# A change to a kernel

A Trainium2 kernel in raw Bass. Each change is traced through the code before it is run; then its result is given, and at the end why.

## The inputs

From the reference program:

~~~python
kernel_name = 'mk_gnn_resnorm_d1_gnn_r8_1e477b'
_drawn_inputs = setup_inputs
def setup_inputs(seed: int=0):
    np.random.seed(seed)
    _w = jnp.asarray
    def _rec_inputs():
        import jax
        import jax.numpy as jnp
        _gk = jax.random.key(seed)
        x = -8.776e-05 + 1 * jax.random.normal(jax.random.fold_in(_gk, 1), (1250, 512), jnp.float32)
        _s = jax.random.randint(jax.random.fold_in(_gk, 2), (10000,), 0, 1250, jnp.int32)
        _d = jax.random.randint(jax.random.fold_in(_gk, 3), (10000,), 0, 1250, jnp.int32)
        _loop = jnp.arange(1250, dtype=jnp.int32)
        src = jnp.concatenate([_s, _d, _loop])
        dst = jnp.concatenate([_d, _s, _loop])
        _o = jnp.argsort(dst, stable=True)
        src = src[_o]
        dst = dst[_o]
        return (x, src, dst)
    x, src, dst = _rec_inputs()
    def _L0_gnn_setup():
        import jax, jax.numpy as jnp
        import numpy as np
        N_NODES = 1250
        IN_F = 512
        OUT_F = 512
        N_EDGES = 20000
        GRID_SIZE = 5
        SPLINE_ORDER = 3
        ALPHA = 0.2
        def _grid():
            step = 2.0 / GRID_SIZE
            return jnp.arange(-SPLINE_ORDER, GRID_SIZE + SPLINE_ORDER + 1, dtype=jnp.float32) * step - 1.0
        def _b_splines(x, grid):
            x = x[..., None]
            bases = ((x >= grid[:-1]) & (x < grid[1:])).astype(x.dtype)
            for p in range(1, SPLINE_ORDER + 1):
                left = (x - grid[:-(p + 1)]) / (grid[p:-1] - grid[:-(p + 1)]) * bases[..., :-1]
                right = (grid[p + 1:] - x) / (grid[p + 1:] - grid[1:-p]) * bases[..., 1:]
                bases = left + right
            return bases
        key = jax.random.key(seed)
        k1, k2, k3, k4, k5, k6 = jax.random.split(key, 6)
        h = jax.random.normal(k1, (N_NODES, IN_F), dtype=jnp.float32)
        edge_index = jax.random.randint(k2, (2, N_EDGES), 0, N_NODES, dtype=jnp.int64)
        xav = float(np.sqrt(2.0 / (IN_F + OUT_F))) * 1.414
        W = jax.random.normal(k3, (IN_F, OUT_F), dtype=jnp.float32) * xav
        a = jax.random.normal(k4, (2 * OUT_F, 1), dtype=jnp.float32) * float(np.sqrt(2.0 / (2 * OUT_F + 1)))
        base_w = jax.random.normal(k5, (OUT_F, IN_F), dtype=jnp.float32) * xav
        n_coef = GRID_SIZE + SPLINE_ORDER
        spline_w = jax.random.normal(k6, (OUT_F, IN_F, n_coef), dtype=jnp.float32) * 0.1
        return {'h': h, 'W': W, 'a': a, 'base_w': base_w, 'spline_w': spline_w, 'edge_index': edge_index}
    _L0_gnn_all = _L0_gnn_setup()
    _L0_gnn_in = {k: v for k, v in _L0_gnn_all.items() if k in ('W', 'a', 'base_w', 'spline_w')}
    del _L0_gnn_all
    return {'x': x, 'src': src, 'dst': dst, 'L0_gnn_W': _L0_gnn_in['W'], 'L0_gnn_a': _L0_gnn_in['a'], 'L0_gnn_base_w': _L0_gnn_in['base_w'], 'L0_gnn_spline_w': _L0_gnn_in['spline_w']}
def setup_inputs(seed=0):
    import zlib
    import numpy as np
    out = dict(_drawn_inputs(seed))
    spreads = {}
    factors = {}
    for name, (base, spread) in spreads.items():
        noise = np.random.default_rng([zlib.crc32(name.encode()), seed]).standard_normal(out[name].shape)
        drawn = base * np.exp(spread * noise) if base else spread * noise
        out[name] = jnp.asarray(drawn.astype(out[name].dtype))
    for name, factor in factors.items():
        out[name] = (out[name] * factor).astype(out[name].dtype)
    return out
~~~

## The kernel

This version passes the check below. Parts that the changes do not touch are left out, as marked.

~~~python
import math
from contextlib import ExitStack
import concourse.bass as bass
from concourse import mybir
N = 1250
F = 512
NC = 168
NBLK = NC // 2
NCP = 176
NT = 10
RP = 1280
LASTP = N - 128 * (NT - 1)
DW = 50
ND = N // DW
CW = DW * NT
LW = 32
LND = RP // LW
MV = LW * NT
TB = 8
NB = NC // TB
NV = NC - 1
NOWHERE = 1255
RB = 4
BY_SCALAR = 2
PLAIN = (0, 1)
SINGLE = PLAIN + (BY_SCALAR, NB - 2, NB - 1)
LANES = 8
MID, PER_TILE, PER_BATCH = 45, 75, 602
WIDE, NARROW = 158.0, 90.0
STEP, HALFWAY = 75.25, (NC - 1) / 2
def reach(t):
    return WIDE - (WIDE - NARROW) * ((t - HALFWAY) / HALFWAY) ** 2
def groups():
    found, b = [], 0
    while b < NB:
        n = 1 if b in SINGLE or b + 1 in SINGLE else 2
        found.append((b, n))
        b += n
    return found
GROUPS = groups()
NG = len(GROUPS)
IN_LANES = [b not in PLAIN + (BY_SCALAR,) for b, _ in GROUPS]
GROUP_OF = [g for g, (_, n) in enumerate(GROUPS) for _ in range(n)]
def reach_of(g):
    b, n = GROUPS[g]
    most = max(reach(t) + 1 for t in range(TB * b, TB * (b + n)))
    step = LANES if IN_LANES[g] else 2
    return step * math.ceil(most / step)
REACH = [reach_of(g) for g in GROUP_OF]
def middle(t):
    return MID + PER_BATCH * (t // TB) + PER_TILE * (t % TB)
def stretches(t):
    lo, hi = max(middle(t) - REACH[t // TB], 0), min(middle(t) + REACH[t // TB], ND * CW)
    return [(w, max(lo, CW * w), min(hi, CW * w + CW)) for w in range(lo // CW, (hi - 1) // CW + 1)]
FIRST_TILE = [min(t for t in range(NV) if w in [p[0] for p in stretches(t)]) for w in range(ND)]
LAST_TILE = [max(t for t in range(NV) if w in [p[0] for p in stretches(t)]) for w in range(ND)]
FIRST_OF = [next(p[1] for p in stretches(FIRST_TILE[w]) if p[0] == w) for w in range(ND)]
def reached(t, w):
    return max((hi for u in range(t) for v, lo, hi in stretches(u) if v == w), default=CW * w)
def parts_of(t):
    parts = []
    for w, lo, hi in stretches(t):
        old = min(max(reached(t, w), lo), hi) if t > FIRST_TILE[w] else lo
        parts += [(w, a, b) for a, b in ((lo, old), (old, hi)) if a < b]
    return parts
NP = 8
RINGED = (3, 5, 7, 9, 11, 13)
SLOT = 5120
HALF, NEXT, BEGUN = 512, 880, 180
FIRST_ROWS = (0, 256, 768, N)
ALU = mybir.AluOpType
ACT = mybir.ActivationFunctionType
AX = mybir.AxisListType
F32 = mybir.dt.float32
F16 = mybir.dt.float16
BF16 = mybir.dt.bfloat16
F32R = mybir.dt.float32r
I32 = mybir.dt.int32
U16 = mybir.dt.uint16
F8 = mybir.dt.float8e4
BIG = 1.0e30
SLOPE = 0.2
EPS = 1e-5
CLAMPED = "the table of ranges is clamped on the chip before it is loaded"
SETUP = {n: k + 1 for k, n in enumerate(
    ["im", "mid", "tile", "im8", "lane", "nought", "id0", "ident", "rest", "xpad", "bigb", "wpad", "half", "eps", "down", "up"]
    + [f"bias{p}" for p in range(2 * NP + 1)] + ["lplace", "limits"])}
def build(nc, x, xT, edges, dstN, WT, a2, baseT, splT, out):
    with ExitStack() as ctx:
        def sb(name, shape, dt=F32):
            return ctx.enter_context(nc.sbuf_tensor(name, shape, dt))
        def sem(name):
            return ctx.enter_context(nc.semaphore(name))
        PS = ctx.enter_context(nc.psum_tensor("PS", [128, 8, 512], F32))
        ident = sb("ident", [128, 128])
        im = sb("im", [128, MV], F16)
        one_still = sb("one_still", [128, 1, 128], BF16)
        one_moving = sb("one_moving", [128, 1, MV], BF16)
        mk = sb("mk", [128, NCP, 2], F16)
        mk_by = sb("mk_by", [128, TB])
        off = sb("off", [128, TB // 2, 2 * REACH[BY_SCALAR]], F16)
        lane = sb("lane", [128, LANES])
        im8 = sb("im8", [128, MV // LANES], F16)
        lk = sb("lk", [128, NCP, 2], F16)
        kk = sb("kk", [128, 1, 2], F16)
        mm = sb("mm", [128, 2, 2], I32)
        lplace = sb("lplace", [128, LND, 2])
        r_size = sb("r_size", [1, 5], U16)
        tile_of = sb("tile_of", [128, 2])
        bound = sb("bound", [128, 2, 2])
        bend = sb("bend", [128, 2, 2])
        outside = sb("outside", [128, 3, 2])
        block_of = sb("block_of", [128, 2, 2], I32)
        way = sb("way", [128, 2, 2])
        ends = sb("ends", [128, 4, 2])
        most = sb("most", [8, 1])
        limit = sb("limit", [1, 5, 4])
        turns = sb("turns", [1, 2])
        half = sb("half", [128, 1])
        av = sb("av", [128, 4, 2])
        wa = sb("wa", [128, 4, 2])
        bias = sb("bias", [128, 2 * NP + 2])
        s_part = sb("s_part", [128, NT])
        tmax = sb("tmax", [128, NT])
        top = sb("top", [128, LW + 2])
        sm = sb("sm", [128, 3, NT])
        gentle = sb("gentle", [128, N])
        den = sb("den", [128, 2, NT])
        den0 = sb("den0", [128, 4])
        st = sb("st", [128, 5, 6])
        mv = sb("mv", [128, 5, 2])
        sd = sb("sd", [128, 5])
        nb = sb("nb", [128, 5])
        eps = sb("eps", [128, 1])
        arena = sb("arena", [128, 39 * SLOT // 4])
        base = nc.sbuf_base - 39 * SLOT
        def at(name, slot, shape, dt=F32, off=0):
            return nc.alloc_sbuf_tensor_at(name, shape, dt, offset=base + slot * SLOT + off)
        xh = at("xh", 0, [128, NT, F], F32R)
        trow = at("trow", 4, [128, RP])
        t_row = nc.dram_tensor("t_row", (2, RP), F32)
        C = at("C", 5, [128, NT, RP], U16)
        Z = at("Z", 10, [128, NT, RP], BF16)
        xt0 = at("xt0", 19, [128, 4, RP])
        oh = [at(f"oh{k}", 23 + k, [128, TB, MV], BF16) for k in range(len(PLAIN))]
        oh_by = at("oh_by", 18, [128, TB, MV], BF16)
        oh8 = [at(f"oh8{k}", 23 + k, [128, 2 * TB, MV], F8) for k in range(RB)]
        still = [at(f"still{k}", slot, [128, 2 * TB, 128], BF16) for k, slot in enumerate((27, 28, 37, 38))]
        nought = at("nought", 28, [128, HALF], BF16, 4096)
        xl = at("xl", 15, [128, NT, F], F32R)
        xt = at("xt", 19, [128, 4, RP])
        ph = at("ph", 23, [128, 3, NT, 128], F32R)
        pl = at("pl", 26, [128, 3, NT, 128], F32R)
        yr = at("yr", 29, [128, 2, F])
        W4 = 4 * F * 2
        R = 23 * SLOT
        scrap = at("scrap", 0, [128, RP], BF16, R + 11 * W4 + 2048)
        ex = at("ex", 33, [128, 3, RP])
        wt = at("wt", 29, [128, 4, F])
        ei = at("ei", 31, [128, 2, NCP], I32)
        et = at("et", 31, [128, 2, NCP], I32, 1408)
        mid = at("mid", 31, [128, NCP], F32, 2816)
        dn = at("dn", 33, [128, 2, 128], I32)
        hit = [at(f"hit{k}", 34 + k, [128, 2 * TB, MV // LANES], F16) for k in range(2)]
        pat8 = at("pat8", 34, [128, NCP, LANES], F8, 1280)
        gk = at("gk", 35, [128, NCP, 2], F16, 1280)
        mi = at("mi", 31, [128, NCP], I32, 3520)
        ln = at("ln", 31, [128, NCP], I32, 4224)
        gi = at("gi", 34, [128, NCP], I32, 2688)
        war = at("war", 33, [128, 128], F32, 2048)
        strow = at("strow", 32, [128, 2, 384])
        left_col, left_sq, left_in, reach_col = (at(f"left{k}", 36, [128, NCP], F32, 704 * k) for k in range(4))
        left_key = at("left_key", 36, [128, NCP, 2], F32, 2816)
        NSR, NWS, NWR, NLR = 3, 3, 3, 3
        v_at = (12, 13, 14), (10, 11, 8), (5, 6, 7)
        vset = [[at(f"v{s}{k}", slot, [128, RP]) for k, slot in enumerate(v_at[s])] for s in range(3)]
        s_at = (33, 35), (4, 9), (34, 36)
        sh, sl = ([at(f"s{j}{k}", s_at[k][j], [128, RP], F32R) for k in range(NSR)] for j in range(2))
        w_at = (37 * SLOT + 2048, R + 8 * W4 + 2048, R)
        wh = [at(f"wh{k}", 0, [128, 2, F], F32R, o) for k, o in enumerate(w_at)]
        wring = [at(f"wring{k}", 0, [128, 2, F], F32, o + W4) for k, o in enumerate(w_at)]
        l_at = [R + 10 * W4 + 2048, R + 11 * W4 + 2048] + [R + k * W4 for k in range(2, 8)] + [
            k * W4 for k in range(5)] + [15 * SLOT, 15 * SLOT + W4]
        wl = [at(f"wl{k}", 0, [128, 2, F], F32R, o) for k, o in enumerate(l_at)]
        xr = at("xr", 17, [128, 5, F])
        s_edge, s_dn, s_w, s_xt, s_xh, s_xr, s_out = (sem(f"s_{n}") for n in (
            "edge", "dn", "w", "xt", "xh", "xr", "out"))
        s_xa = [sem(f"s_xa{i}") for i in range(2)]
        s_wr = [sem(f"s_wr{i}") for i in range(NWR)]
        s_wh = [sem(f"s_wh{i}") for i in range(NWS)]
        s_tline = sem("s_tline")
        s_setup = sem("s_setup")
        (s_reach, s_bits, s_col, s_mk, s_bound, s_left, s_tab, s_mi, s_ln, s_table, s_hit, s_mv, s_head, s_ovk, s_ovm, s_ovs, s_ova, s_ovz, s_marked, s_early, s_near, s_touch, s_first, s_next, s_begun, s_late, s_tmax, s_small, s_z, s_p, s_two, s_den, s_rden, s_plo,
         s_a3, s_b3, s_spl, s_slo, s_wlo, s_res, s_bns, s_bna, s_rstd, s_nb, s_fin) = (
            sem(f"v_{n}") for n in (
                "reach", "bits", "col", "mk", "bound", "left", "tab", "mi", "ln", "table", "hit", "mv", "head", "ovk", "ovm", "ovs", "ova", "ovz", "marked", "early", "near", "touch", "first", "next", "begun", "late", "tmax", "small", "z", "p", "two", "den", "rden", "plo",
                "a3", "b3", "spl", "slo", "wlo", "res", "bns", "bna", "rstd", "nb", "fin"))
        (s_lk, s_gk, s_by_mk, s_off, s_by, s_sq, s_neg, s_war, s_wa, s_srow, s_trow, s_scol, s_cnt, s_hole, s_gentle, s_ex, s_phi, s_ya, s_ev, s_abs, s_q2, s_a2,
         s_silu, s_shi, s_root, s_fina, s_flat) = (sem(f"a_{n}") for n in (
             "lk", "gk", "by_mk", "off", "by", "sq", "neg", "war", "wa", "srow", "trow", "scol", "cnt", "hole", "gentle", "ex", "phi", "ya", "ev", "abs", "q2", "a2",
             "silu", "shi", "root", "fina", "flat"))
        (s_rt, s_war_p, s_wa_p, s_sr, s_sc, s_tb, s_ct, s_ovp, s_t, s_agg, s_back, s_unit, s_tile, s_again) = (
            sem(f"t_{n}") for n in (
                "rt", "war", "wa", "sr", "sc", "tb", "ct", "ovp", "t", "agg", "back", "unit", "tile", "again"))
        units = [(g, h, q) for g in range(2) for h in range(2) for q in range(NP + 1)]
        NU = len(units)
        HU = NU // 2
        ring = [u for u in range(NU) if u % HU in RINGED]
        kept = [v for v in range(HU) if v not in RINGED]
        spl = [u for u in range(NU) if units[u][2]]
        sq6, sq2 = (1 / 6) ** 0.5, 0.5 ** 0.5
        GR, G0 = (N - 5 * 128, 5 * 128), (0, N - 5 * 128)
        TURNED = GR[0] - 128
        TCH = ((0, 384), (384, 768), (768, 1024), (1024, RP))
        LOADS_AT = 9
        NEGATIVE_AT = {7 + k: k for k in range(NT)}
        ADDED = (0, 4, NT - 3)
        TAKEN = [(w, 2) for w in range(0, 22, 2)] + [(22, 1), (23, 1), (24, 1)]
        MARKED, NEAR = 20, 2
        TABLE = 19
        def done(b):
            return min(TB * b + TB, NV)
        def taken(w):
            return next(k + 1 for k, (v, n) in enumerate(TAKEN) if v <= w < v + n)
        def within(v, lo, hi):
            return nc.s_assert_within(v, lo, hi, skip_runtime_bounds_check_because=CLAMPED)
        def loaded(e, table, lo, hi, least, most):
            _, v = nc.values_load_multi_w_load_instructions(
                table[0:1, lo:hi], engines=[e.engine], min_val=least, max_val=most,
                skip_runtime_bounds_check_because=CLAMPED)
            return [within(t, least, most) for t in v]
        def pieces(j):
            return tuple(zip(FIRST_ROWS, FIRST_ROWS[1:])) if j == 0 else ((0, N),)
        def upto(j, p=0):
            return p + 1 if j == 0 else j + 3
        def blocks(j, p):
            return ((0, 2), (2, 6), (6, NT))[p] if j == 0 else (0, NT)
        def upto_low(j, p=0):
            return p + 1 if j == 0 else j + 2
        def blocks_added(j, p):
            return ((0, ADDED[1]), (ADDED[1], NT))[p] if j == 0 else (0, NT)
        def blocks_low(j, p):
            return ((2, 6), (6, NT + 2))[p] if j == 0 else (0, NT)
        def places(j, a, b):
            return (place(j, a), place(j, a) + b - a) if j == 0 else (a, b)
        def smalls(j):
            return 3 * j
        def ps_t(j):
            return PS[:, 0:5, :].rearrange("p b c -> p (b c)")[:, RP * (j % 2):RP * (j % 2) + RP]
        def place(j, k):
            return (k + (2 * (j % 2) if j else NT - 2)) % NT
        def nodes(w):
            if w < 4:
                return 128 * w, min(128 * w + 128, TURNED)
            n = TURNED if w == 4 else G0[1] + 128 * (w - 5)
            return n, n + 128
        def out_bank(w):
            return 2 + w % 2 if w < 4 else w % 8
        RESTS, FLAT_AT, AGAIN_AT = 3, (HU + 1, HU + 2), (HU, HU + 2)
        def low(u):
            v = u % HU
            return wl[len(kept) + ring.index(u) % NLR if v in RINGED else kept.index(v)]
        def split_low(u):
            return u < HU or u % HU in RINGED
        def lows(u):
            return sum(split_low(k) for k in range(u + 1))
        def w_source(u):
            g, h, q = units[u]
            t = baseT if q == 0 else splT[q - 1]
            return t[256 * h:256 * h + 256, :].rearrange("(c p) o -> p c o", p=128)
        full = [u for u in range(NU) if split_low(u)]
        def w_full(u):
            return full.index(u) % NWR
        def unit_used(u):
            if u % HU == HU - 1:
                return s_tile, 5 * (u // HU + 1)
            return s_unit, u + 1 - u // HU
        def bufs(u):
            return [t[:, :].rearrange("p (a r) -> p a r", a=2)[:, :, 0:GR[units[u][0]]] for t in vset[u % 3]]
        def parts(b, u):
            return whole_parts(b, u)[:, :, 0:GR[units[u][0]]]
        def whole_parts(b, u):
            return b[(u + 2) % NSR][:, :].rearrange("p (a r) -> p a r", a=2)
        block = ctx.enter_context(nc.Block())
        @block.sync
        def _(e):
            e.dma_start(ei[:, :, :], edges).then_inc(s_edge, 16)
            e.dma_start(dn[0:NBLK, :, :], dstN.rearrange("b (j e) -> b j e", j=2)).then_inc(s_dn, 16)
            e.dma_start(wt[:, :, :], WT.rearrange("(c p) i -> p c i", p=128)).then_inc(s_w, 16)
            e.dma_start(av[:, :, :], a2.rearrange("(c p) i -> p c i", p=128)).then_inc(s_w, 16)
            e.dma_start(xt0[:, :, 0:N], xT.rearrange("(c p) r -> p c r", p=128)).then_inc(s_xt, 16)
            e.wait_ge(s_srow, 2)
            for k, (lo, hi) in enumerate(TCH):
                e.dma_start(t_row[:, lo:hi].unsqueeze(0), strow[32 * k + 1:32 * k + 2, :, 0:hi - lo]).then_inc(s_tline, 16)
            e.wait_ge(s_tline, 64)
            e.dma_start(trow[:, :], t_row[0:1, :].partition_broadcast(128)).then_inc(s_trow, 16)
            e.dma_start(gentle[:, :], t_row[1:2, 0:N].partition_broadcast(128)).then_inc(s_gentle, 16)
            def weights(j):
                u = full[j]
                if j == 0:
                    e.wait_ge(s_agg, 1)
                elif j == 2:
                    e.wait_ge(s_agg, NT)
                elif j == 3:
                    e.wait_ge(s_wr[2 % NWR], 16 * (2 // NWR + 1))
                    e.wait_ge(s_wh[2 % NWS], 16 * (2 // NWS + 1))
                if j >= NWR:
                    e.wait_ge(s_wlo, j - NWR + 1)
                e.dma_start(wring[j % NWR][:, :, :], w_source(u)).then_inc(s_wr[j % NWR], 16)
            def residual_rows(g):
                if g == 0:
                    e.dma_start(xr[:, 0:4, :], x[0:512, :].rearrange("(w p) i -> p w i", p=128)).then_inc(s_xr, 16)
                    e.dma_start(xr[:, 4, :], x[TURNED:GR[0], :]).then_inc(s_xr, 16)
                else:
                    e.wait_ge(s_out, 16 * 5)
                    e.dma_start(xr[:, :, :], x[G0[1]:N, :].rearrange("(w p) i -> p w i", p=128)).then_inc(s_xr, 16)
            def store(w):
                n0, n1 = nodes(w)
                if w == NT - 1:
                    for k in range(2):
                        c = slice(F // 2 * k, F // 2 * k + F // 2)
                        e.wait_ge(s_fin, 6 + k)
                        e.dma_start(out[n0:n1, c], xr[:, w % 5, c]).then_inc(s_out, 16)
                    return
                if 5 <= w < NT - 1:
                    e.wait_ge(s_fina, w - 4)
                else:
                    e.wait_ge(s_fin, w + 1 if w < 5 else 6)
                e.dma_start(out[n0:n1, :], xr[0:n1 - n0, w % 5, :]).then_inc(s_out, 16)
            for u in range(3):
                weights(u)
            for u in range(1, NU + 1):
                if u + 2 in full and u + 2 >= 3:
                    weights(full.index(u + 2))
                if u == 6:
                    residual_rows(0)
                if 5 < u - HU - RESTS <= 10:
                    store(u - HU - RESTS - 6)
                if u == HU + RESTS + 11:
                    residual_rows(1)
            for w in range(5, NT):
                store(w)
            e.wait_ge(s_out, 16 * NT + 16)
        @block.gpsimd
        def _(e):
            e.iota(im[:, :], [[1, MV]], base=-MV // 2, channel_multiplier=0,
                   allow_small_or_imprecise_dtypes=True).then_inc(s_setup, 1)
            e.iota(mid[:, :], [[PER_BATCH, NCP // TB], [PER_TILE, TB]], base=MID, channel_multiplier=0,
                   allow_small_or_imprecise_dtypes=True).then_inc(s_setup, 1)
            e.iota(tile_of[:, :], [[1, 2]], base=0, channel_multiplier=2,
                   allow_small_or_imprecise_dtypes=True).then_inc(s_setup, 1)
            e.iota(im8[:, :], [[LANES, MV // LANES]], base=-MV // 2, channel_multiplier=0,
                   allow_small_or_imprecise_dtypes=True).then_inc(s_setup, 1)
            e.iota(lane[:, :], [[1, LANES]], base=0, channel_multiplier=0,
                   allow_small_or_imprecise_dtypes=True).then_inc(s_setup, 1)
            e.memset(nought[:, :], 0.0).then_inc(s_setup, 1)
            e.memset(ident[:, :], 0.0).then_inc(s_setup, 1)
            e.wait_ge(s_setup, SETUP["id0"])
            e.affine_select(out=ident[:, :], in_=ident[:, :], compare_op=ALU.not_equal, fill=1.0, base=0,
                            pattern=[[-1, 128]], channel_multiplier=1).then_inc(s_setup, 1)
            e.memset(xh[:, NT - 1, :].bitcast(F32), 0.0).then_inc(s_setup, 1)
            e.memset(xt0[:, :, N:RP], 0.0).then_inc(s_setup, 1)
            e.memset(bias[:, 2 * NP + 1:2 * NP + 2], BIG).then_inc(s_setup, 1)
            e.memset(ex[:, 0:3, N:RP], 0.0).then_inc(s_setup, 1)
            e.memset(half[:, :], 0.5).then_inc(s_setup, 1)
            e.memset(eps[:, :], EPS).then_inc(s_setup, 1)
            e.iota(way[:, 0, :], [[-1, 2]], base=NC, channel_multiplier=-2,
                   allow_small_or_imprecise_dtypes=True).then_inc(s_setup, 1)
            e.iota(way[:, 1, :], [[1, 2]], base=1, channel_multiplier=2,
                   allow_small_or_imprecise_dtypes=True).then_inc(s_setup, 1)
            for p in range(NP):
                e.memset(bias[:, p:p + 1], 5.5 - (p + 2)).then_inc(s_setup, 1)
            for p in range(NP):
                e.memset(bias[:, NP + p:NP + p + 1], 0.5 ** 0.5 * (5.5 - (p + 2))).then_inc(s_setup, 1)
            e.memset(bias[:, 2 * NP:2 * NP + 1], 2.0 * (1 / 6) ** 0.5).then_inc(s_setup, 1)
            e.iota(lplace[:, :, :], [[MV, LND], [0, 2]], base=MV // 2, channel_multiplier=0,
                   allow_small_or_imprecise_dtypes=True).then_inc(s_setup, 1)
            for k in range(4):
                e.memset(limit[:, 1, k:k + 1], (-1.0, 1.0, -1.0, 1.0)[k])
# ... lines 380 to 402 left out
        def _(e):
            def moving(g):
                b, h = GROUPS[g][0], REACH[GROUPS[g][0]]
                if g == 0:
                    e.wait_ge(s_mk, 1)
                e.tensor_tensor(
                    oh[g][:, :, 0:2 * h].rearrange("p k (m b) -> p k m b", b=2),
                    im[:, MV // 2 - h:MV // 2 + h].rearrange("p (m b) -> p m b", b=2).unsqueeze(1)
                    .broadcast_to([128, TB, h, 2]),
                    mk[:, TB * b:TB * b + TB, :].unsqueeze(2).broadcast_to([128, TB, h, 2]), ALU.is_equal).then_inc(s_mv, 1)
# ... lines 413 to 423 left out
            def lane_table(table, key):
                e.wait_ge(s_setup, SETUP["lane"])
                e.wait_ge(s_ln, 2)
                e.tensor_tensor(table[:, :, :], lane[:, :].unsqueeze(1).broadcast_to([128, NCP, LANES]),
                                key[:, :].unsqueeze(2).broadcast_to([128, NCP, LANES]), ALU.is_equal, saturate=False
                                ).then_inc(s_table, 1)
            def lanes(g):
                b, n = GROUPS[g]
                k, m, q = TB * n, 2 * REACH[b] // LANES, LANES // 4
                if sum(IN_LANES[0:g + 1]) == 1:
                    e.wait_ge(s_table, 1)
                e.wait_ge(s_hit, sum(IN_LANES[0:g + 1]))
                e.tensor_tensor(
                    oh8[g % RB][:, 0:k, 0:LANES * m].bitcast(I32).rearrange("p k (m b) -> p k m b", b=q),
                    hit[g % 2][:, 0:k, 0:m].unsqueeze(3).broadcast_to([128, k, m, q]),
                    pat8[:, TB * b:TB * b + k, :].bitcast(I32).unsqueeze(2).broadcast_to([128, k, m, q]), ALU.mult).then_inc(s_mv, 1)
            def places_of(k):
                return im[:, MV // 2:MV // 2 + 128].rearrange("p (m b) -> p m b", b=2).unsqueeze(1).broadcast_to(
                    [128, k, 64, 2])
            def one_hot_still(g):
                b, n = GROUPS[g]
                k = TB * n
                if g >= RB:
                    e.wait_ge(s_ct, done(sum(GROUPS[g - RB]) - 1))
                e.tensor_tensor(still[g % RB][:, 0:k, :].rearrange("p k (m b) -> p k m b", b=2), places_of(k),
                                lk[:, TB * b:TB * b + k, :].unsqueeze(2).broadcast_to([128, k, 64, 2]), ALU.is_equal
                                ).then_inc(s_head, 1)
# ... lines 451 to 482 left out
            def least_and_most():
                e.wait_ge(s_dn, 16)
                e.tensor_reduce(mm[0:NBLK, 0, :], dn[0:NBLK, :, :], AX.X, ALU.min).then_inc(s_tab, 1)
                e.tensor_reduce(mm[0:NBLK, 1, :], dn[0:NBLK, :, :], AX.X, ALU.max).then_inc(s_tab, 1)
            def left_tiles():
                e.wait_ge(s_tab, 2)
                e.wait_ge(s_bound, 7)
                for v in range(2):
                    e.scalar_tensor_tensor(out=outside[0:NBLK, v, :], in0=mm[0:NBLK, v, :], scalar=float(NT),
                                           in1=bound[0:NBLK, v, :], op0=ALU.mult, op1=(ALU.is_lt, ALU.is_gt)[v]
                                           ).then_inc(s_tab, 1)
                e.tensor_scalar(block_of[0:NBLK, :, :], mm[0:NBLK, :, :], 5, None, ALU.arith_shift_right
                                ).then_inc(s_tab, 1)
            def left_any():
                e.wait_ge(s_tab, 4)
                e.tensor_tensor(outside[0:NBLK, 2, :], outside[0:NBLK, 0, :], outside[0:NBLK, 1, :], ALU.max
                                ).then_inc(s_tab, 1)
# ... lines 500 to 509 left out
            def most_of_tiles():
                e.wait_ge(s_rt, 1)
                e.tensor_reduce(most[:, :], PS[0:8, 7, 128:128 + NBLK], AX.X, ALU.max).then_inc(s_tab, 1)
            def most_of_halves():
                e.wait_ge(s_rt, 2)
                e.tensor_reduce(limit[:, 0, :], PS[0:1, 7, 256:264].rearrange("p (k j) -> p k j", j=2), AX.X, ALU.max
                                ).then_inc(s_tab, 1)
            def left_none():
                e.wait_ge(s_tab, 11)
                e.wait_ge(s_setup, SETUP["limits"])
                e.tensor_tensor(limit[:, 4, :], limit[:, 0, :], limit[:, 1, :], ALU.mult).then_inc(s_tab, 1)
                e.tensor_scalar(turns[:, 0:1], limit[:, 0, 0:1], 0.0, None, ALU.is_equal).then_inc(s_tab, 1)
            def left_limits():
                e.wait_ge(s_tab, 12)
                e.tensor_tensor(limit[:, 4, :], limit[:, 4, :], limit[:, 2, :], ALU.add).then_inc(s_tab, 1)
                e.wait_ge(s_tab, 14)
                e.scalar_tensor_tensor(out=limit[:, 4, :], in0=limit[:, 3, :], scalar=turns[:, 0:1], in1=limit[:, 4, :],
                                       op0=ALU.mult, op1=ALU.add).then_inc(s_tab, 1)
            first_tile, first_block, after_block = (limit[:, 4, k:k + 1] for k in (0, 2, 3))
            def left_numbers():
                e.wait_ge(s_tab, 15)
                ends_of = limit[:, 4, :].rearrange("p (k j) -> p k j", j=2)
                sizes = r_size[:, 0:4].rearrange("p (k j) -> p k j", j=2)
                e.tensor_copy(sizes[:, :, 0], ends_of[:, :, 0]).then_inc(s_tab, 1)
                e.tensor_tensor(sizes[:, :, 1], ends_of[:, :, 1], ends_of[:, :, 0], ALU.subtract).then_inc(s_tab, 1)
                e.tensor_tensor(turns[:, 1:2], after_block, first_block, ALU.subtract).then_inc(s_tab, 1)
            def left_table():
                e.wait_ge(s_tab, 18)
                e.scalar_tensor_tensor(out=r_size[:, 4:5], in0=limit[:, 4, 1:2], scalar=first_tile, in1=turns[:, 1:2],
                                       op0=ALU.subtract, op1=ALU.mult).then_inc(s_tab, 1)
            def left_inside():
                e.wait_ge(s_sq, 1)
                e.wait_ge(s_reach, 2)
                e.tensor_tensor(left_in[:, :], left_sq[:, :], reach_col[:, :], ALU.is_lt).then_inc(s_left, 1)
            def left_keys():
                e.wait_ge(s_left, 1)
                e.scalar_tensor_tensor(out=left_key[:, :, :], in0=left_in[:, :].unsqueeze(2).broadcast_to([128, NCP, 2]),
                                       scalar=30000.0, in1=left_col[:, :].unsqueeze(2).broadcast_to([128, NCP, 2]),
                                       op0=ALU.mult, op1=ALU.add).then_inc(s_left, 1)
            e.wait_ge(s_lk, 1)
            e.wait_ge(s_setup, SETUP["im"])
            def marks(w0, w1, j0=0, j1=NT):
                d = slice(DW * w0, DW * w1)
                return e.tensor_scalar(Z[:, j0:j1, d], C[:, j0:j1, d], 0.0, BIG, ALU.is_equal, ALU.mult)
# ... lines 554 to 593 left out
            def greatest_of(j, d, k):
                return e.tensor_tensor_reduce(out=scrap[:, d], in0=trow[:, d], in1=Z[:, j, d], scale=1.0,
                                              scalar=-BIG, op0=ALU.subtract, op1=ALU.max, accum_out=top[:, k:k + 1])
            def bent(j, lo, hi):
                if j >= 3:
                    e.wait_ge(s_t, upto(j - 3, len(pieces(j - 3)) - 1))
                e.wait_ge(s_trow, 16)
                e.wait_ge(s_scol, 4)
                e.wait_ge(s_gentle, 16)
                return e.scalar_tensor_tensor(out=ex[:, j % 3, lo:hi], in0=gentle[:, lo:hi], scalar=s_part[:, j:j + 1],
                                              in1=trow[:, lo:hi], op0=ALU.add, op1=ALU.max)
            e.wait_ge(s_left, 2)
            with e.Fori(0, tiles) as j:
# ... lines 607 to 610 left out
                with e.Fori(within(n0, 0, LND * NC), within(n1, 1, LND * NC)) as n:
# ... lines 612 to 623 left out
                    e.wait_ge(s_trow, 16)
                    e.wait_ge(s_hole, taken(MARKED - 1))
                    e.wait_ge(s_touch, n + 1)
                    e.wait_ge(s_scol, 4)
                    greatest_of(0, slice(0, DW * MARKED), LW).then_inc(s_early, 1)
                    e.wait_ge(s_cnt, len(TAKEN))
                    marks(MARKED, ND, 0, NEAR).then_inc(s_near, 1)
                    bent(0, 0, HALF).then_inc(s_first, 1)
                    e.wait_ge(s_early, n + 1)
                    e.wait_ge(s_ovp, n + 1)
                    e.wait_ge(s_near, n + 1)
                    e.tensor_tensor(C[:, :, d], C[:, :, d], PS[:, 7, 0:MV].rearrange("p (b a) -> p a b", a=NT), ALU.add
                                    ).then_inc(s_ova, 1)
                    greatest_of(0, slice(DW * MARKED, N), LW + 1).then_inc(s_late, 1)
                    e.wait_ge(s_ova, n + 1)
                    e.wait_ge(s_late, n + 1)
# ... lines 640 to 656 left out
            def greatest(j):
                if j == 0:
                    e.wait_ge(s_touch, left + 1)
                    e.tensor_reduce(tmax[:, 0:1], top[:, :], AX.X, ALU.max).then_inc(s_tmax, 1)
                    return
                e.wait_ge(s_tmax, j)
                e.tensor_tensor_reduce(out=scrap[:, 0:N], in0=trow[:, 0:N], in1=Z[:, j, 0:N], scale=1.0, scalar=-BIG,
                                       op0=ALU.subtract, op1=ALU.max, accum_out=tmax[:, j:j + 1]).then_inc(s_tmax, 1)
# ... lines 665 to 678 left out
            def weigh(j, p=0):
                lo, hi = pieces(j)[p]
                b = ex[:, j % 3, lo:hi]
                e.wait_ge(s_ex, upto(j, p))
                e.wait_ge(s_cnt, len(TAKEN))
                e.scalar_tensor_tensor(out=b, in0=b, scalar=1.0, in1=C[:, j, lo:hi], op0=ALU.min, op1=ALU.mult,
                                       accum_out=den0[:, p:p + 1] if j == 0 else den[:, 0, j:j + 1]
                                       ).then_inc(s_p, 1)
# ... lines 687 to 697 left out
            def p_low(j, p=0):
                a, b = places(j, *blocks_low(j, p))
                e.wait_ge(s_phi, upto(j, p + 1) if j == 0 else upto(j))
                if j >= 3:
                    e.wait_ge(s_agg, j - 2)
                e.tensor_tensor(pl[:, j % 3, a:b, :].rearrange("p k r -> p (k r)"), ps_t(j)[:, 128 * a:128 * b],
                                ph[:, j % 3, a:b, :].rearrange("p k r -> p (k r)").bitcast(F32), ALU.subtract
                                ).then_inc(s_plo, 1)
# ... lines 706 to 776 left out
            def residual(w):
                k = w % 5
                if w < 4:
                    e.wait_ge(s_again, w + 1)
                else:
                    e.wait_ge(s_tile, w + 1)
                e.wait_ge(s_xr, 32 if w < 5 else 48)
                e.tensor_tensor(xr[:, k, :], PS[:, out_bank(w), :], xr[:, k, :], ALU.add).then_inc(s_res, 1)
            def moments(w):
                k = w % 5
                e.wait_ge(s_res, w + 1)
                e.bn_stats(st[:, k, :], xr[:, k, :]).then_inc(s_bns, 1)
                e.wait_ge(s_bns, w + 1)
                if w >= 5:
                    e.wait_ge(s_fin, 5)
                e.bn_aggr(mv[:, k, :], st[:, k, :]).then_inc(s_bna, 1)
# ... lines 793 to 831 left out
        def _(e):
# ... lines 833 to 858 left out
            def st_rows():
                e.wait_ge(s_sr, 1)
                e.copy(strow[0:98, 0, :], PS[0:98, 6, 0:384]).then_inc(s_srow, 1)
                e.mul(strow[0:98, 1, :], PS[0:98, 6, 0:384], SLOPE).then_inc(s_srow, 1)
            def evacuate_counts(w, n):
                ps = PS[:, w % 6:w % 6 + n, 0:CW].rearrange("p w (b a) -> p a w b", a=NT)
                c, z = (t[:, :, DW * w:DW * (w + n)].rearrange("p a (w b) -> p a w b", w=n) for t in (C, Z))
                e.wait_ge(s_ct, LAST_TILE[w + n - 1] + 1)
                e.copy(c, ps).then_inc(s_cnt, 1)
                if w >= MARKED:
                    return
                if w == 0:
                    e.wait_ge(s_setup, SETUP["bigb"])
                e.activation(z, ps, ACT.Relu, bias=bias[:, 2 * NP + 1:2 * NP + 2], scale=-BIG).then_inc(s_hole, 1)
            def minus_x(k):
                e.wait_ge(s_xh, 32)
                e.mul(xl[:, k, :], xh[:, k, :].bitcast(F32), -1.0).then_inc(s_neg, 1)
# ... lines 876 to 897 left out
            def grow(j, p=0):
                lo, hi = pieces(j)[p]
                b = ex[:, j % 3, lo:hi]
                if (j, p) != (0, 0):
                    e.wait_ge(s_z, j + 1)
                e.wait_ge(s_small, smalls(j + 1))
                e.activation(b, b, ACT.Exp, bias=sm[:, 1, j:j + 1]).then_inc(s_ex, 1)
            def p_high(j, p=0):
                a, b = places(j, *blocks(j, p))
                e.wait_ge(s_t, upto(j, p))
                if j >= 3:
                    e.wait_ge(s_agg, j - 2)
                e.copy(ph[:, j % 3, a:b, :].rearrange("p k r -> p (k r)"), ps_t(j)[:, 128 * a:128 * b]
                       ).then_inc(s_phi, 1)
            def normalise(j):
                e.wait_ge(s_agg, j + 1)
                e.wait_ge(s_rden, j + 1)
                if j >= 2:
                    e.wait_ge(s_back, j - 1)
                e.mul(yr[:, j % 2, :], PS[:, 5 + j % 2, :], den[:, 1, j:j + 1]).then_inc(s_ya, 1)
            def evacuate(j):
                e.wait_ge(s_back, j + 1)
                e.copy(xt[:, :, 128 * j:128 * j + 128], PS[:, 7, :].rearrange("p (f r) -> p f r", f=4)).then_inc(s_ev, 1)
# ... lines 921 to 934 left out
                    e.activation(bw, agg_in, ACT.Silu).then_inc(s_silu, 1)
                    return
                e.activation(bw, agg_in, ACT.Abs, bias=bias[:, q - 1:q], scale=2.5).then_inc(s_abs, 1)
                e.activation(bq, agg_in, ACT.Square, bias=bias[:, NP + q - 1:NP + q], scale=2.5 * sq2).then_inc(s_q2, 1)
                e.wait_ge(s_abs, spl.index(u) + 1)
                e.activation(ba, bw, ACT.Square, bias=bias[:, 2 * NP:2 * NP + 1], scale=-sq6).then_inc(s_a2, 1)
            def base_high(u):
                if units[u][2] == 0:
                    e.wait_ge(s_silu, u // (NP + 1) + 1)
                else:
                    e.wait_ge(s_spl, spl.index(u) + 1)
                if u >= NSR:
                    e.wait_ge(*unit_used(u - NSR))
                elif u < 2:
                    e.wait_ge(s_t, upto(NT - 3) if u == 0 else upto(NT - 1))
                if units[u][2] == 0:
                    e.copy(parts(sh, u), bufs(u)[0]).then_inc(s_shi, 1)
                else:
                    e.activation(parts(sh, u), bufs(u)[0], ACT.Relu).then_inc(s_shi, 1)
            def roots(w0, w1):
                k = slice(w0 % 5, w0 % 5 + w1 - w0)
                e.wait_ge(s_bna, w1)
                e.activation(sd[:, k], mv[:, k, 1], ACT.Sqrt, bias=eps[:, :]).then_inc(s_root, 1)
            def scale(w):
                if 5 <= w < NT - 1:
                    k = w % 5
                    y = xr[:, k, :]
                    e.wait_ge(s_nb, w - 4)
                    e.activation(y, y, ACT.Identity, bias=nb[:, k:k + 1], scale=sd[:, k:k + 1]).then_inc(s_fina, 1)
            def flat(f):
                e.wait_ge(s_tile, f + 1)
                e.copy(xt[:, f, 0:TURNED], PS[:, f, 0:TURNED]).then_inc(s_flat, 1)
            def last_marks(j0, j1):
                d = slice(DW * MARKED, N)
                e.wait_ge(s_p, 1)
                e.activation(Z[:, j0:j1, d], C[:, j0:j1, d], ACT.Relu, bias=bias[:, 2 * NP + 1:2 * NP + 2], scale=-BIG
                             ).then_inc(s_marked, 1)
            grow(0, 0)
            grow(0, 1)
            grow(0, 2)
            p_high(0, 0)
            p_high(0, 1)
            p_high(0, 2)
            grow(1)
            last_marks(NEAR, NEAR + 1)
            last_marks(NEAR + 1, NT)
            p_high(1)
            grow(2)
            normalise(0)
            p_high(2)
            grow(3)
            for j in range(1, NT - 1):
                if j == NT - 2:
                    outer(0)
                    base_high(0)
                if j > 1:
                    p_high(j + 1)
                if j == 2:
                    grow(4)
                if j < NT - 2:
                    normalise(j)
                    evacuate(j - 1)
                if 1 < j < NT - 3:
                    grow(j + 3)
            e.wait_ge(s_setup, SETUP[f"bias{2 * NP}"])
            outer(1)
            normalise(NT - 2)
            evacuate(NT - 3)
            outer(2)
            base_high(1)
            normalise(NT - 1)
            evacuate(NT - 2)
            base_high(2)
            outer(3)
            outer(4)
            evacuate(NT - 1)
            for u in range(4, NU + 1):
                base_high(u - 1)
                if u - 1 in FLAT_AT:
                    flat(2 * FLAT_AT.index(u - 1))
                    flat(2 * FLAT_AT.index(u - 1) + 1)
                if u + 1 < NU:
                    outer(u + 1)
                if u == HU + RESTS + 5:
                    e.wait_ge(s_setup, SETUP["eps"])
                    roots(0, 5)
            for w in range(5, NT):
                roots(w, w + 1)
                scale(w)
        @block.tensor
        def _(e):
            def ends_along():
                e.wait_ge(s_wa, 1)
                e.wait_ge(s_tab, 9)
                e.wait_ge(s_setup, SETUP["ident"])
                e.transpose(PS[0:8, 7, 128:128 + NBLK], ends[0:NBLK, :, :].rearrange("p k j -> p (k j)"),
                            ident[0:NBLK, 0:NBLK]).then_inc(s_rt, 1)
            def most_along():
                e.wait_ge(s_tab, 10)
                e.transpose(PS[0:1, 7, 256:264], most[:, :], ident[0:8, 0:8]).then_inc(s_rt, 1)
            def w_times_a(c):
                if c == 0:
                    e.wait_ge(s_w, 32)
                    e.matmul(PS[:, 6, 0:128], nought[:, 0:128], nought[:, 0:128], start=True, stop=True)
                for k in range(4):
                    m = e.matmul(PS[32 * k:32 * k + 2, 6, 0:128], av[:, c, :], wt[:, c, 128 * k:128 * k + 128],
                                 start=(c == 0), stop=(c == 3))
                if c == 3:
                    m.then_inc(s_war_p, 1)
            def wa_column():
                e.wait_ge(s_war, 1)
                e.wait_ge(s_setup, SETUP["ident"])
                for it in range(4):
                    q = 32 * it
                    if it >= 2:
                        e.wait_ge(s_wa_p, it - 1)
                    e.transpose(PS[:, 6 + it % 2, 2 * (it // 2):2 * (it // 2) + 2], war[q:q + 2, :], ident[q:q + 2, q:q + 2]
                                ).then_inc(s_wa_p, 1)
            def st_rows(it):
                if it == 0:
                    e.wait_ge(s_wa, 1)
                    e.wait_ge(s_xt, 16)
                    e.wait_ge(s_setup, SETUP["xpad"])
                    e.matmul(PS[:, 6, 0:384], nought[:, 0:128], nought[:, 0:384], start=True, stop=True)
                for k, (lo, hi) in enumerate(TCH):
                    m = e.matmul(PS[32 * k:32 * k + 2, 6, 0:hi - lo], wa[:, it, :], xt0[:, it, lo:hi], start=(it == 0),
                                 stop=(it == 3))
                if it == 3:
                    m.then_inc(s_sr, 1)
            def s_column():
                e.wait_ge(s_srow, 2)
                e.wait_ge(s_tab, 11)
                for k, (lo, hi) in enumerate(TCH):
                    q = 32 * k
                    if k >= 2:
                        e.wait_ge(s_sc, k - 1)
                    for j in range(lo // 128, hi // 128):
                        m = e.transpose(PS[:, 6 + k % 2, 2 * j:2 * j + 2],
                                        strow[q:q + 2, 0, 128 * j - lo:128 * j - lo + 128], ident[q:q + 2, q:q + 2])
                    m.then_inc(s_sc, 1)
            def keep_warm(n, bank=6):
                for k in range(n):
                    e.matmul(PS[:, bank, 0:CW], nought[:, 0:128], nought[:, 0:CW], start=True, stop=True)
            e.wait_ge(s_setup, SETUP["nought"])
            keep_warm(14)
            for g, (b, n) in enumerate(GROUPS):
                if b == BY_SCALAR:
                    e.wait_ge(s_by, 1)
                else:
                    e.wait_ge(s_mv, g + 1 - (b > BY_SCALAR))
                e.wait_ge(s_head, g + 1)
                moved = oh8[g % RB] if IN_LANES[g] else oh_by if b == BY_SCALAR else oh[g]
                held = still[g % RB]
                for t in range(TB * b, done(b + n - 1)):
                    k, o = t - TB * b, middle(t) - REACH[b]
                    if b == BY_SCALAR and k == TB // 2:
                        keep_warm(3, 7)
                        e.wait_ge(s_by, 2)
                    for w, lo, hi in parts_of(t):
                        if w >= 6 and lo == FIRST_OF[w] and t == FIRST_TILE[w]:
                            e.wait_ge(s_hole, taken(w - 6))
                        m = e.matmul(PS[:, w % 6, lo - CW * w:hi - CW * w], held[:, k, :], moved[:, k, lo - o:hi - o],
                                     start=(t == FIRST_TILE[w]), stop=(t == LAST_TILE[w]))
                    m.then_inc(s_ct, 1)
                if g == 1:
                    for c in range(4):
                        w_times_a(c)
                if g == 2:
                    wa_column()
                if g == 4:
                    ends_along()
                if g == 5:
                    most_along()
                if g in (3, 4, 5, 6):
                    st_rows(g - 3)
                if g == 9:
                    s_column()
                if g == LOADS_AT:
                    e.wait_ge(s_tab, TABLE)
                    left = loaded(e, r_size, 4, 5, 1, LND * NC)[0]
            e.wait_ge(s_scol, 4)
            with e.Fori(0, left) as n:
                e.wait_ge(s_ovm, n + 1)
                e.nop(nofuse=True)
                e.matmul(PS[:, 7, 0:MV], one_still[:, 0, :], one_moving[:, 0, :], start=True, stop=True
                         ).then_inc(s_ovp, 1)
            def turn(j, p=0):
                a, b = blocks(j, p)
                e.wait_ge(s_p, upto(j, p))
                if b == NT:
                    e.wait_ge(s_setup, SETUP["wpad"])
                if j >= 2:
                    e.wait_ge(s_plo, j)
                for k in range(a, b):
                    if j and k == 8:
                        e.wait_ge(s_plo, j + 1)
                    q = place(j, k)
                    m = e.transpose(ps_t(j)[:, 128 * q:128 * q + 128], ex[:, j % 3, 128 * k:128 * k + 128], ident[:, :])
                m.then_inc(s_t, 1)
            def sums(j, i, p=0):
                pp, xs = ((ph, xh), (pl, xh), (ph, xl))[i]
                end = 2 if j else 1
                a, b = (blocks, blocks_low, blocks_added)[i](j, p)
                if j >= 2 and i == 0:
                    e.wait_ge(s_ya, j - 1)
                if j == 0 and i == 0:
                    e.wait_ge(s_xh, 32)
                if j == 0 and i == 2:
                    e.wait_ge(s_xa[p], (16, 48)[p])
                if i == 0:
                    e.wait_ge(s_phi, upto(j, p))
                if i == 1:
                    e.wait_ge(s_plo, upto_low(j, p))
                for t in range(a, b):
                    m = e.matmul(PS[:, 5 + j % 2, :], pp[:, j % 3, place(j, t), :], xs[:, t % NT, :],
                                 start=(i == 0 and t == 0), stop=(i == end and t == b - 1 >= NT - 1))
                if i == end and b >= NT:
                    m.then_inc(s_agg, 1)
            def back(j):
                e.wait_ge(s_ya, j + 1)
                if j:
                    e.wait_ge(s_ev, j)
                for f in range(4):
                    m = e.transpose(PS[:, 7, 128 * f:128 * f + 128], yr[:, j % 2, 128 * f:128 * f + 128], ident[:, :])
                m.then_inc(s_back, 1)
            e.wait_ge(s_trow, 16)
            keep_warm(16)
            e.wait_ge(s_tmax, 1)
            keep_warm(5)
            e.wait_ge(s_ex, 1)
            keep_warm(2)
            turn(0, 0)
            turn(0, 1)
            sums(0, 0, 0)
            turn(0, 2)
            sums(0, 0, 1)
            sums(0, 0, 2)
            sums(0, 2, 0)
            sums(0, 2, 1)
            sums(0, 1, 0)
            turn(1)
            sums(0, 1, 1)
            for j in range(1, NT):
                sums(j, 0)
                sums(j, 1)
                if j + 1 < NT:
                    turn(j + 1)
                back(j - 1)
                sums(j, 2)
            def operands(u):
                e.wait_ge(s_shi, u + 1)
                e.wait_ge(s_slo, u + 1)
                e.wait_ge(s_wh[u % NWS], 16 * (u // NWS + 1))
                e.wait_ge(s_wlo, lows(u))
            def product(u, ic, tl):
                g, h, q = units[u]
                w = 5 * g + tl
                wide = wh[u % NWS]
                first = h == 0 and q == 0 and ic == 0
                last = h == 1 and q == NP and ic == 1
                if first and w == 0:
                    e.wait_ge(s_plo, NT + 1)
                elif first and 5 <= w < 8:
                    e.wait_ge(s_ev, NT)
                elif first and w >= 8:
                    e.wait_ge(s_flat, w - 7)
                hi, lo = whole_parts(sh, u), whole_parts(sl, u)
                for n, (sx, wx) in enumerate(((hi, wide), (hi, low(u)), (lo, wide))):
                    begins, ends_ = first and n == 0, last and n == 2
                    if w < 4:
                        m = e.matmul(PS[:, w, 0:TURNED], wx[:, ic, 128 * w:128 * w + 128], sx[:, ic, 0:TURNED],
                                     start=begins, stop=ends_)
                    else:
                        c = TURNED if w == 4 else 128 * tl
                        m = e.matmul(PS[:, out_bank(w), :], sx[:, ic, c:c + 128], wx[:, ic, :], start=begins, stop=ends_)
                return m
            def again(w):
                if w == 0:
                    e.wait_ge(s_flat, 4)
                elif w >= 2:
                    e.wait_ge(s_res, w - 1)
                for f in range(4):
                    m = e.transpose(PS[:, out_bank(w), 128 * f:128 * f + 128], xt[:, f, 128 * w:128 * w + 128], ident[:, :])
                m.then_inc(s_again, 1)
            for u in range(NU - 2):
                operands(u)
                if u == HU - 1:
                    for tl in range(5):
                        product(u, 0, tl)
                        product(u, 1, tl).then_inc(s_tile, 1)
                else:
                    for ic in range(2):
                        for tl in range(5):
                            m = product(u, ic, tl)
                    m.then_inc(s_unit, 1)
                if u == 0:
                    back(NT - 1)
                if u in AGAIN_AT:
                    again(2 * AGAIN_AT.index(u))
                    again(2 * AGAIN_AT.index(u) + 1)
            operands(NU - 2)
            for tl in range(5):
                product(NU - 2, 0, tl)
                m = product(NU - 2, 1, tl)
                if tl == 4:
                    m.then_inc(s_unit, 1)
                if tl == 0:
                    operands(NU - 1)
                product(NU - 1, 0, tl)
                product(NU - 1, 1, tl).then_inc(s_tile, 1)
def kernel(x, src, dst, L0_gnn_W, L0_gnn_a, L0_gnn_base_w, L0_gnn_spline_w):
    import numpy as np
    import concourse.bacc as bacc
    from concourse.bass_utils import run_bass_kernel_spmd
    x = np.ascontiguousarray(x)
    pad = NC * 128 - np.asarray(src).shape[0]
    tail = ((0, NCP - NC), (0, 0))
    srcp = np.pad(np.asarray(src), (0, pad), constant_values=4095)
    dstp = np.pad(np.asarray(dst), (0, pad), constant_values=4095)
    dste = np.pad(np.asarray(dst), (0, pad), constant_values=NOWHERE)
    cols = [np.pad(v.reshape(NC, 128), tail, constant_values=4095).T for v in (srcp, dstp)]
# ... lines 1256 to 1266 left out
    args = [nc.dram_tensor(f"in_{k}", v.shape, mybir.dt.from_np(v.dtype), kind="ExternalInput").ap()
            for k, v in arrays.items()]
    o = nc.dram_tensor("out_0", (N, F), F32, kind="ExternalOutput").ap()
# ... lines 1270 to 1273 left out
~~~

## The check

Each version is built for the chip and then run in the instruction-level simulator with its race detector on. The run must end, and the outputs must be finite and agree with the reference within bounds. A version can fail by a data race, a semaphore race, a deadlock, NaN or inf, wrong values, a read of memory that it has not written, or a refusal by the build. The simulator fills memory that was never written with NaN and refuses most reads of bytes that still belong to an earlier tile.

## Change 1, to the kernel above

~~~diff
--- before.py
+++ after.py
@@ -216,7 +216,7 @@
         NEGATIVE_AT = {7 + k: k for k in range(NT)}
         ADDED = (0, 4, NT - 3)
         TAKEN = [(w, 2) for w in range(0, 22, 2)] + [(22, 1), (23, 1), (24, 1)]
-        MARKED, NEAR = 20, 2
+        MARKED, NEAR = 18, 2
         TABLE = 19
         def done(b):
             return min(TB * b + TB, NV)
~~~

### Trace

1. One hunk. `MARKED, NEAR = 20, 2` becomes `18, 2`. `MARKED` is used in Scalar's `evacuate_counts` (`if w >= MARKED: return`) and `last_marks`, and in Vector's left-over loop (`e.wait_ge(s_hole, taken(MARKED - 1))`, `greatest_of(0, slice(0, DW * MARKED), LW)`, `marks(MARKED, ND, 0, NEAR)`, `greatest_of(0, slice(DW * MARKED, N), LW + 1)`). Touched, among others: `Z`, `C`, `scrap`, `top`, and semaphores `s_hole`, `s_near`, `s_marked`. `NEAR` keeps its value.

2. Column split. Before, `DW * MARKED` is 1000; now it is 900. The early maximum reads `Z[:, 0, 0:900]`, the late one 900:1250. `marks(18, 25, 0, 2)` writes tiles 0 and 1 of `Z` from 900 on, and `last_marks(2, 3)` and `last_marks(3, NT)` write the other eight tiles from 900 on. Scalar's Relu writes windows 0 to 17, which is 0:900. Is any column of `Z` left without a writer? No: 0:900 and 900:1250 join exactly in all ten tiles.

3. Count of `s_hole`. `TAKEN` is (0,2), (2,2), ..., (20,2), (22,1), (23,1), (24,1): 14 entries, from 11 pairs and 3 singles. The printed increment is `e.activation(z, ps, ACT.Relu, ...).then_inc(s_hole, 1)`, reached when w < `MARKED`. Before: w = 0, 2, ..., 18, ten increments. Now: w = 0, 2, ..., 16, nine increments. The entry (18,2) copies to `C`, increments `s_cnt`, and returns.

4. First waiter, Vector: `taken(MARKED - 1)` was `taken(19)`, 10; it is now `taken(17)`. Entry (16,2) is index 8, so the value is 9. This wait follows the new count.

5. Second waiter, Tensor: `if w >= 6 and lo == FIRST_OF[w] and t == FIRST_TILE[w]: e.wait_ge(s_hole, taken(w - 6))`. This has no `MARKED` in it. It protects PSUM bank w % 6 before the next window begins there. First trip, w = 6: `taken(0)` = 1, met. Middle, w = 12: `taken(6)` = 4, met. w = 22 and 23: `taken(16)` and `taken(17)` = 9, met by the ninth increment. Last, w = 24 (`ND` = 1250 // 50 = 25): `taken(18)`, entry (18,2) at index 9, so 10.

6. Is the w = 24 wait really issued? Window 24 spans 12000 to 12500. Batch 19 is single; its reach is ceil of about 113 to a multiple of 8, so 120. `middle(157)` = 45 + 11438 + 375 = 11858, and 11858 + 120 = 11978, short of 12000. `middle(158)` = 11933, and 11933 + 120 = 12053, which enters window 24. `FIRST_TILE[24]` is 158 and `FIRST_OF[24]` is 12000. In `parts_of(158)`, t equals `FIRST_TILE`, so `old = lo` and the part (24, 12000, 12053) survives with `lo` equal to `FIRST_OF`. The condition holds and Tensor waits for `s_hole` >= 10.

7. Can another instruction supply the tenth increment? `last_marks` increments `s_marked`, Vector's `marks` increments `s_near`, and the printed `evacuate_counts` is the only place naming `.then_inc(s_hole, 1)`. The callers of `evacuate_counts` are among lines left out, but its body returns for every w from 18 on, whoever calls it. The passing maximum of ten also equals exactly the ten windows pairs below 20.

8. What the others do meanwhile. Tensor has completed tiles up to 157, so `s_ct` stops at 158 at most. Scalar's entry (20,2) needs `LAST_TILE[21]` + 1, where tile 147 is last (11106 - 136 = 10970 < 11000), so 148: met. Entry (22,1) needs 154: met. Entry (23,1) covers 11500 to 12000; tile 160 has middle 12085 and reach 104, 11981 < 12000, so it needs at least 161: never met. Scalar halts there, and even its later entries carry no `s_hole` increment. Vector's `e.wait_ge(s_cnt, len(TAKEN))` needs 14 and cannot be met either.

9. Remaining places: `last_marks` waits `s_p` >= 1 and reads `C` columns 900 on, after `weigh` waited for all counts. Nothing there is reached. No operand changes dtype, memory or engine, so nothing new bears on legality.

10. Weighing: the column partition stays whole and Vector's own wait scales, but Tensor's `taken(w - 6)` for the last window asks for 10 where only 9 increments exist. That is certain on every schedule and comes before any output is written. The forecast is a hang, with Tensor at tile 158 waiting on `s_hole`.

Verdict before the run: it deadlocks (chance of passing: 2 in 100).

### Result

The version deadlocked.

~~~text
DeadlockException: Deadlock detected!
simulate(): machine quiescent with 17 timeline(s) still parked — deadlock:
  The program has branches, so an instruction said to be still to come may never run.
  Core 0: PE is stuck at I-2483 (Matmult, kernel.py:1096): a_hole (Sem175) is 9 and must be >= 10. Everything found on this core that adds to it has run; ACT I-1468 (Activation, kernel.py:872) is the last in program order.
  Core 0: DVE is stuck at I-598 (TensorScalarPtr, kernel.py:553): a_cnt (Sem174) is 12 and must be >= 14. ACT I-1485 (TensorCopy, kernel.py:867) would add 1, but A
~~~

## Trying a fix

Steps 5 to 7 found this: PE's `a_hole` is 9 and must be >= 10, `taken(18)`, since entry (18,2) now only copies. A repair must signal that window 18 has left its bank; `s_cnt` counts that copy. Message cut after "but A".

~~~diff
--- before.py
+++ after.py
@@ -1093,5 +1093,5 @@
                     for w, lo, hi in parts_of(t):
                         if w >= 6 and lo == FIRST_OF[w] and t == FIRST_TILE[w]:
-                            e.wait_ge(s_hole, taken(w - 6))
+                            e.wait_ge(s_hole if w - 6 < MARKED else s_cnt, taken(w - 6))
                         m = e.matmul(PS[:, w % 6, lo - CW * w:hi - CW * w], held[:, k, :], moved[:, k, lo - o:hi - o],
                                      start=(t == FIRST_TILE[w]), stop=(t == LAST_TILE[w]))
~~~

Every `TAKEN` entry adds one to `s_cnt`, and entry (18,2) brings the tenth without needing window 24, so Tensor can go on. That copy is then the only reader of window 18's bank. Windows 6 to 23 keep `s_hole`, which covers the Relu after the copy. Scalar's later increments follow in order. The remaining risk is a left-out line that assumes the old column split; the printed ones follow `MARKED`. Chance of passing: 88 in 100.

The patched version passed the check.

The pass confirms that the wait on `s_cnt` releases Tensor at window 24 and that the race detector accepts the new order; the patched version was not run on a chip. The patch cures the fault: that copy is the entry's one read of its PSUM banks. It keeps `MARKED` at 18 and gives up nothing of the change. The risk from left-out lines named in the forecast did not show.

## Why change 1 failed

The rule, from the code and the message: a wait can ask no more than the increments that exist. The target of `e.wait_ge(s_hole, taken(w - 6))` comes from `TAKEN`, while the increments stop at `if w >= MARKED: return`.

With 20 the wait was safe: ten entries lay below 20, and w - 6 never exceeds 18.

A chip would hang too; the hang page of the Trainium skill lists unsatisfiable semaphore waits as a cause.

The trace in hindsight. Steps 3, 5 and 6 decided it, and they hold: nine increments against a request for 10 at tile 158. Step 8's halt of Scalar at (23,1) leaves 11 pairs and one single done, which is the 12 that the message shows for `a_cnt`. Step 7 left open the callers of `evacuate_counts` in omitted lines, closing this through the early return; the message confirms that everything found that adds to `a_hole` had run.

To carry over. When a constant decides which iterations increment a semaphore, recount every waiter on that semaphore, including those whose target is computed without the constant, up to the last index they ask for.
